# A change to a kernel

A Trainium2 kernel in raw Bass. Each change is traced through the code before it is run; then its result is given, and at the end why.

## The inputs

The reference program's inputs, by name, type and shape:

~~~text
x: float32 [32, 56, 128]
ctx_1024: float32 [32, 1500, 128]
mask_BxS2_bk0: bool [32, 1500]
L0_attn_in_proj_w: float32 [512, 128]
L0_attn_A_log: float32 [256, 16]
L0_attn_B_mat: float32 [256, 16]
L0_attn_C_mat: float32 [256, 16]
L0_attn_out_proj_w: float32 [128, 256]
L0_attn_ln_w: float32 [128]
L0_attn_ln_b: float32 [128]
L0_xattn_ln_x_g: float32 [128]
L0_xattn_ln_x_b: float32 [128]
L0_xattn_ln_l_g: float32 [128]
L0_xattn_ln_l_b: float32 [128]
L0_xattn_q_gamma: float32 [64]
L0_xattn_k_gamma: float32 [64]
L0_xattn_W_q: float32 [128, 128]
L0_xattn_W_kv: float32 [128, 256]
L0_xattn_W_out: float32 [128, 128]
L0_xattn_b_out: float32 [128]
L0_ffn_router_w: float32 [8, 128]
L0_ffn_w1: float32 [128, 1024]
L0_ffn_w2: float32 [1024, 128]
L1_attn_norm_scale: float32 [128]
L1_attn_in_proj_w: float32 [128, 512]
L1_attn_in_proj_b: float32 [512]
L1_attn_out_proj_w: float32 [256, 128]
L1_attn_out_proj_b: float32 [128]
L1_attn_dt_in_w: float32 [256, 64]
L1_attn_dt_in_b: float32 [64]
L1_attn_dt_out_w: float32 [64, 256]
L1_attn_dt_out_b: float32 [256]
L1_attn_b_proj_w: float32 [256, 16]
L1_attn_b_proj_b: float32 [16]
L1_attn_c_proj_w: float32 [256, 16]
L1_attn_c_proj_b: float32 [16]
L1_attn_conv_kernel: float32 [4, 256]
L1_attn_conv_bias: float32 [256]
L1_attn_a_log: float32 [256, 16]
L1_attn_d: float32 [256]
L1_attn_dt_bias: float32 [256]
L1_xattn_Wq: float32 [128, 128]
L1_xattn_bq: float32 [128]
L1_xattn_Wkv: float32 [128, 256]
L1_xattn_bkv: float32 [256]
L1_xattn_Wp: float32 [128, 128]
L1_xattn_bp: float32 [128]
L1_ffn_gate_weight: float32 [8, 128]
L1_ffn_e_score_correction_bias: float32 [8]
L1_ffn_gate_proj: float32 [8, 64, 128]
L1_ffn_up_proj: float32 [8, 64, 128]
L1_ffn_down_proj: float32 [8, 128, 64]
~~~

## The kernel

This version passes the check below. Parts that the changes do not touch are left out, as marked.

~~~python
from contextlib import ExitStack, contextmanager
import numpy as np
import concourse.bass as bass
from concourse import mybir
ALU = mybir.AluOpType
ACT = mybir.ActivationFunctionType
F32 = mybir.dt.float32
BF16 = mybir.dt.bfloat16
U8 = mybir.dt.uint8
AX = mybir.AxisListType.X
RMAX = bass.bass_isa.ReduceOp.max
P = 128
B, L, D = 32, 56, 128
T = B * L
T2 = 2 * L
NT = T // T2
NC = 4
CH = T // NC
BC = B // NC
TPC = NT // NC
INNER = 256
DS = 16
S2 = 1500
KP = 125
KT = S2 // KP
NX = 4
E = 8
# ... lines 28 to 30 left out
class Counted:
    def __init__(self, sem):
        self.sem, self.base = sem, 0
    def __call__(self, count):
        return self.base + count
def wait_apart(eng, sem, count, spare):
    eng.wait_ge(sem, count)
    eng.sem_inc(spare)
class Core:
    def __init__(self, nc, dram, out, ctx):
        self.nc, self.dram, self.out, self.ctx = nc, dram, out, ctx
        self.counted = {}
        self.apart = self.sem("apart")
    def sb(self, name, shape, dt=F32):
        return self.ctx.enter_context(self.nc.sbuf_tensor(name, shape, dt))
    def sem(self, name):
        return self.ctx.enter_context(self.nc.semaphore(name))
# ... lines 48 to 52 left out
def scope(core, stage):
    with ExitStack() as ctx:
        def sb(name, shape, dt=F32):
            return ctx.enter_context(core.nc.sbuf_tensor(f"{stage}_{name}", shape, dt))
        def psum(name, shape, dt=F32):
            return ctx.enter_context(core.nc.psum_tensor(f"{stage}_{name}", shape, dt))
        yield sb, psum
# ... lines 60 to 64 left out
def stage_constants(core):
    nc = core.nc
    core.ident = core.sb("ident", [P, P])
    core.ones = core.sb("ones", [P, P])
    core.eps_ln = core.sb("eps_ln", [P, 1])
    core.eps_rms = core.sb("eps_rms", [P, 1])
    core.selector = core.sb("selector", [96, 32, P], BF16)
    core.x_tm = core.sb("x_tm", [T2, NT, D])
    core.xT = core.sb("xT", [D, T])
    zeroed, loaded = core.sem("const_zeroed"), core.sem("const_loaded")
    with nc.Block() as block:
        @block.gpsimd
        def _(pool):
            pool.memset(core.ident[:, :], 0.0).then_inc(zeroed, 1)
            pool.memset(core.ones[:, :], 1.0)
            pool.memset(core.eps_ln[:, :], LN_EPS)
            pool.memset(core.eps_rms[:, :], 1e-6)
            pool.wait_ge(zeroed, 1)
            pool.affine_select(out=core.ident[:, :], in_=core.ident[:, :], compare_op=ALU.not_equal,
                               fill=1.0, base=0, pattern=[[-1, P]], channel_multiplier=1)
        @block.sync
        def _(sp):
            sp.dma_start(core.x_tm[:, :, :], core.dram["x"].rearrange("b t d -> (b t) d")
                         .rearrange("(n p) d -> p n d", p=T2)).then_inc(loaded, 16)
            sp.wait_ge(loaded, 16)
def stage_norm(core, name, project=None, factor=1.0, rms=False, gain=None, shift=None,
# ... lines 91 to 93 left out
    roots, scales, normed, turned, kept = (core.shared(s) for s in ("n_roots", "n_scales", "n_normed", "n_turned", "n_kept"))
    squared = core.shared("n_squared")
    with scope(core, name) as (sb, psum):
# ... lines 97 to 99 left out
        keep = core.x_tm if residual else sb("keep", [T2, NT, D])
# ... lines 101 to 105 left out
        with nc.Block() as block:
            @block.tensor
            def _(pe):
                for c in range(NC + 2):
# ... lines 110 to 114 left out
                    if c >= 2 and outT:
# ... lines 116 to 119 left out
                        last.then_inc(turned.sem, 1)
            @block.vector
            def _(ve):
# ... lines 123 to 142 left out
                def scale_and_offset(c):
                    tiles = slice(c * TPC, (c + 1) * TPC)
# ... lines 145 to 149 left out
                def take(c):
                    ve.wait_ge(turned.sem, turned(c + 1))
                    if gain is None:
                        ve.tensor_copy(outT(c)[0], outT(c)[1](xt[:, c, 0:CH]))
                    elif shift is None:
                        ve.tensor_scalar(outT(c)[0], outT(c)[1](xt[:, c, 0:CH]), gain, None, ALU.mult)
                    else:
                        ve.tensor_scalar(outT(c)[0], outT(c)[1](xt[:, c, 0:CH]), gain, shift, ALU.mult, ALU.add)
                for c in range(NC + 3):
                    if c < NC:
                        statistics(c)
                    if 1 <= c < NC + 1:
                        scale_and_offset(c - 1)
                    if c >= 3 and outT:
                        take(c - 3)
            @block.scalar
            def _(act):
                eps = core.eps_rms if rms else core.eps_ln
                for c in range(NC + 1):
                    if c < NC:
                        tiles = slice(c * TPC, (c + 1) * TPC)
                        if rms:
                            act.wait_ge(squared.sem, squared(2 * c + 2))
                        else:
                            act.wait_ge(moments.sem, moments(c + 1))
                        act.activation(std[:, tiles], mv[:, tiles, 1], ACT.Sqrt, bias=eps[0:T2, :]).then_inc(roots.sem, 1)
                    if c:
                        act.wait_ge(scales.sem, scales(2 * c))
                        for n in range((c - 1) * TPC, c * TPC):
                            last = act.activation(keep[:, n, :], z[:, n, :], ACT.Identity,
                                                  bias=offset[:, n:n + 1], scale=rstd[:, n:n + 1])
                        last.then_inc(normed.sem, 1)
            if final:
                @block.sync
                def _(sp):
                    rows = core.out.rearrange("b t d -> (b t) d").rearrange("(n p) d -> p n d", p=T2)
                    for c in range(NC):
                        tiles = slice(c * TPC, (c + 1) * TPC)
                        sp.wait_ge(normed.sem, normed(c + 1))
                        sp.dma_start(rows[:, tiles, :], keep[:, tiles, :]).then_inc(kept.sem, 16)
                    sp.wait_ge(kept.sem, kept(16 * NC))
        projected.base += NC if project else 0
        added.base += NC if project else 0
        stats.base += NC
        moments.base += NC
        squared.base += 2 * NC if rms else 0
        roots.base += NC
        scales.base += 2 * NC
        normed.base += NC
# ... lines 199 to 222 stand in the diff
        c_gp = sb2("c_gp", [NG, 2, P])
        cA = sb2("cA", [P, 2, NG])
        mine = sb2("mine", [P, CPG])
        a_col = sb2("a_col", [P, 1])
        with nc.Block() as block:
            @block.sync
            def _(sp):
                sp.dma_start(win[:, :], d["L0_attn_in_proj_wT"]).then_inc(loads, 16)
                sp.dma_start(lnw[:, :], d["L0_attn_ln"]).then_inc(loads, 16)
# ... lines 232 to 247 stand in the diff
                    pool.memset(mine[:, :], 1.0).then_inc(built, 1)
                    pool.memset(cexp[:, :, :], 0.0).then_inc(built, 1)
                    pool.wait_ge(built, 1)
                    pool.affine_select(out=mine[:, :], in_=mine[:, :], compare_op=ALU.is_ge, fill=0.0,
                                       base=0, pattern=[[-DS, CPG]], channel_multiplier=1).then_inc(built, 1)
                    pool.wait_ge(built, 3)
                    pool.affine_select(out=mine[:, :], in_=mine[:, :], compare_op=ALU.is_ge, fill=0.0,
# ... lines 255 to 284 stand in the diff
                        ve.tensor_tensor(eb[:, h, :, :, :].rearrange("p j i s -> p (j i) s"),
                                         over(spread[:, :].unsqueeze(2), [P, RB, DS]),
                                         over(bcol[:, h, :].unsqueeze(1), [P, RB, DS]), ALU.mult)
                    ve.wait_ge(got, 2)
                    ve.tensor_scalar(cA[:, 1, :], cA[:, 1, :], -0.01, -10.0, ALU.min, ALU.max).then_inc(got, 1)
# ... lines 290 to 352 stand in the diff
                        at = (g % (RB // CPG)) * CPG
                        last = pool.tensor_scalar(cexp[:, g, at:at + CPG], mine[:, :], cA[:, 0, g:g + 1], None, ALU.mult)
                    last.then_inc(made_cexp, 1)
                    pool.memset(selector[:, :, :], 0.0).then_inc(made_selector, 1)
                    for part in range(3):
                        pool.wait_ge(made_selector, 1 + part)
                        pool.affine_select(out=selector[:, :, :], in_=selector[:, :, :], compare_op=ALU.not_equal,
                                           fill=1.0, base=-32 * part, pattern=[[-1, 32], [0, P]],
# ... lines 361 to 455 stand in the diff
VW = DH + 1
HINV = 1.0 / D
def stage_attention(core):
    nc, d = core.nc, core.dram
    with scope(core, "b") as (sb, psum):
        mk = sb("mk", [D, D])
        mv_ext = sb("mv_ext", [D, HB, VW])
        qw = sb("qw", [D, B, QR])
        qblk = sb("qblk", [P, B, HB, L])
        klT = sb("klT", [P, T])
        vl = sb("vl", [L, B, HB, VW])
        aT = sb("aT", [HB * DH, T])
        wout = sb("wout", [HB * DH, D])
        bout = sb("bout", [T2, D])
        negmask = sb("negmask", [B, S2], BF16)
        onehot = sb("onehot", [B, B, QR], BF16)
        xc = sb("xc", [KP, NX, KT, D])
        loads = [core.sem(f"b_load{x}") for x in range(NX)]
        stage_latents(core, mk, mv_ext, qw, qblk, klT, vl, wout, bout, negmask, onehot, xc, loads)
        with scope(core, "bm") as (sb2, _):
            att = sb2("att", [P, B, DH])
            with scope(core, "bl") as (sb3, psum3):
                stage_context(core, sb3, psum3, mk, mv_ext, qw, qblk, klT, vl, att, negmask, onehot, xc, loads)
            heads_to_features(core, "bh", att, aT, None, bout)
        def project(pe, n, out):
            return pe.matmul(out, aT[:, n * T2:(n + 1) * T2], wout[:, :], start=True, stop=True)
        stage_norm(core, "bn", project=project, outT=by_batch(core.xT))
def context_in(core):
    return core.dram["ctx_1024"].rearrange("b (p k) f -> b p k f", k=KT)
def stage_latents(core, mk, mv_ext, qw, qblk, klT, vl, wout, bout, negmask, onehot, xc, ctx_loads):
    nc, d = core.nc, core.dram
    with scope(core, "bq") as (sb, psum):
        w = sb("w", [D, 3, D])
        lng = sb("lng", [D, 4])
        gam = sb("gam", [L, 2, DH])
        lT = sb("lT", [D, T])
        mask8 = sb("mask8", [B, S2], U8)
        loads = core.sem("bq_loads")
        with nc.Block() as block:
            @block.sync
            def _(sp):
# ... lines 497 to 501 left out
                sp.dma_start(wout[:, :], d["L0_xattn_W_out"]).then_inc(loads, 16)
# ... lines 503 to 506 left out
            def _(ve):
                ve.memset(qblk[:, :, :, :], 0.0)
                ve.memset(vl[:, :, :, DH:VW], 1.0)
                ve.memset(mv_ext[:, :, DH:VW], HINV)
                ve.tensor_copy(onehot[:, :, :], over(core.ident[0:B, 0:B].unsqueeze(2), [B, B, QR]))
                ve.wait_ge(loads, 8 * 16)
                ve.tensor_scalar(negmask[:, :], mask8[:, :], 1.0, -NEG, ALU.subtract, ALU.mult)
        stage_norm(core, "bln", residual=False, gain=lng[:, 2:3], shift=lng[:, 3:4], outT=by_batch(lT))
        with scope(core, "bw") as (sb2, psum2):
# ... lines 516 to 523 left out
            qT = sb2("qT", [P, T])
            ps = psum2("ps", [P, 8, 512])
            g = {s: core.sem(f"bw_{s}") for s in ("fold", "mean", "m", "qkv", "taken", "sq", "sq_last", "ss", "root", "inv", "unit",
                                                  "turned", "copied", "wide", "kept", "mkt", "mktc")}
            with nc.Block() as block:
                @block.sync
                def _(sp):
                    for n in range(NX):
                        sp.dma_start(xc[:, n, :, :], context_in(core)[n]).then_inc(ctx_loads[n], 16)
                @block.tensor
                def _(pe):
# ... lines 535 to 538 left out
                    for c in range(NC + 2):
# ... lines 540 to 545 left out
                        if c == 0:
                            pe.wait_ge(g["m"], 2)
                            pe.transpose(ps[:, 5, 0:D], mk[:, :], core.ident[:, :]).then_inc(g["mkt"], 1)
                        if c >= 2:
                            done = c - 2
                            pe.wait_ge(g["unit"], 2 * done + 3)
                            for which in range(2):
# ... lines 553 to 558 left out
                                last.then_inc(g["turned"], 1)
# ... lines 560 to 569 left out
                def _(pool):
                    pool.memset(mkT[:, :, :], 0.0).then_inc(g["mktc"], 1)
                    for c in range(NC - 1):
                        of = slice(c * BC, (c + 1) * BC)
                        pool.wait_ge(g["taken"], 2 * (c + 1) * BC)
                        pool.tensor_tensor(sq[:, of, :, :], qk[:, of, :, :], qk[:, of, :, :], ALU.mult).then_inc(g["sq"], 1)
                @block.scalar
                def _(act):
                    def root(c):
                        of = slice(c * BC, (c + 1) * BC)
                        act.wait_ge(g["ss"], c + 1)
                        act.activation(inv[:, of, :], ss[:, of, :], ACT.Sqrt, scale=1.0 / DH).then_inc(g["root"], 1)
                    for b in range(B):
                        act.wait_ge(g["qkv"], b + 1)
                        act.activation(qk[:, b, :, :], ps[0:L, 1 + b % 4, 0:2 * D].rearrange("p (k d) -> p k d", d=DH),
                                       ACT.Copy).then_inc(g["taken"], 1)
                        act.activation(vl[:, b, :, 0:DH], ps[0:L, 1 + b % 4, 2 * D:3 * D].rearrange("p (h d) -> p h d", d=DH),
                                       ACT.Copy).then_inc(g["taken"], 1)
                        if b == BC - 1:
                            act.wait_ge(g["mkt"], 1)
                            act.wait_ge(g["mktc"], 1)
                            for h in range(HB):
                                rows = slice(h * DH, (h + 1) * DH)
                                act.activation(mkT[rows, h, :], ps[rows, 5, 0:D], ACT.Copy).then_inc(g["mktc"], 1)
# ... lines 594 to 599 left out
                    for n in range(HB * NC):
                        c, h = n // HB, n % HB
                        act.wait_ge(g["wide"], n + 1)
                        act.activation(qw[:, c * BC:(c + 1) * BC, h * L:(h + 1) * L],
                                       ps[:, 1 + n % 4, 0:CH].rearrange("p (b t) -> p b t", t=L), ACT.Copy).then_inc(g["kept"], 1)
                @block.vector
                def _(ve):
# ... lines 607 to 616 left out
                    def sums(c):
                        of = slice(c * BC, (c + 1) * BC)
                        if c < NC - 1:
                            ve.wait_ge(g["sq"], c + 1)
                        else:
                            ve.wait_ge(g["sq_last"], 1)
                        ve.tensor_reduce(ss[:, of, :], sq[:, of, :, :], AX, ALU.add).then_inc(g["ss"], 1)
                    def unit(c):
                        of = slice(c * BC, (c + 1) * BC)
                        ve.wait_ge(g["root"], c + 1)
                        ve.tensor_scalar(inv[:, of, :], inv[:, of, :], 1e-8, None, ALU.max).then_inc(g["inv"], 1)
                        ve.wait_ge(g["inv"], 2 * c + 1)
                        ve.reciprocal(inv[:, of, :], inv[:, of, :]).then_inc(g["inv"], 1)
# ... lines 630 to 635 left out
                    def keep(c):
                        ve.wait_ge(g["turned"], 2 * c + 1)
                        src = ps[:, 6, 0:CH]
                        ve.tensor_copy(qT[:, c * CH:(c + 1) * CH], src)
                        for h in range(HB):
                            rows = slice(h * DH, (h + 1) * DH)
# ... lines 642 to 644 left out
                        ve.wait_ge(g["turned"], 2 * c + 2)
# ... lines 646 to 654 left out
def stage_context(core, sb, psum, mk, mv_ext, qw, qblk, klT, vl, att, negmask, onehot, xc, ctx_loads):
# ... lines 656 to 658 left out
    KS = KT // SUB
# ... lines 660 to 685 left out
    def run(eng, step, steps=STEPS):
# ... lines 687 to 701 left out
    with nc.Block() as block:
        @block.sync
        def _(sp):
            def load(n, k):
                sp.wait_ge(s["mix"], n - NX + 1)
                sp.dma_start(xc[:, k % NX, :, :], ctx_dram[bass.ds(n, 1)].rearrange("a p k f -> p (a k) f")
                             if not isinstance(n, int) else ctx_dram[n]).then_inc(ctx_loads[k % NX], 16)
            with sp.Fori(0, (B - NX) // NX) as i:
                for j in range(NX):
                    load(i * NX + (NX + j), j)
        @block.gpsimd
        def _(pool):
# ... lines 714 to 720 left out
            def step(n, k):
# ... lines 722 to 727 left out
                if a_part(k):
                    wait_apart(pool, s["shift"], 2 * n + 2, core.apart)
# ... lines 730 to 733 left out
                if b_part(k):
# ... lines 735 to 737 left out
                    wait_apart(pool, s["top"], n, core.apart)
# ... lines 739 to 741 left out
        def _(ve):
# ... lines 743 to 747 left out
            def step(n, k):
# ... lines 749 to 758 left out
                if a_part(k):
                    wait_apart(ve, s["stats"], n + 1, core.apart)
# ... lines 761 to 763 left out
                if d_part(k):
                    ve.wait_ge(s["rden"], n - 2)
                    for h in range(HB):
                        rows = slice(h * DH, h * DH + L)
# ... lines 768 to 806 left out
        def _(act):
            load_tables(nc, act, LN_EXP_TABLES)
            def roots(n, buf):
# ... lines 810 to 812 left out
                act.activation(rstd[:, buf, :], rstd[:, buf, :], ACT.Exp, scale=-0.5).then_inc(s["rstd"], 1)
            def step(n, k):
                if a_part(k) and k == 0:
                    act.wait_ge(s["const"], 7)
                if b_part(k):
                    buf = (k - 1) % 2
                    act.activation(kl[:, buf, :], klT[:, bass.ds((n - 1) * L, L)], ACT.Copy).then_inc(s["kl"], 1)
                    for u in range(SUB + 1):
                        if u < SUB:
                            act.wait_ge(s["turned"], n * SUB - SUB + u + 1)
                            act.activation(xcT[:, buf, u * KS * KP:(u + 1) * KS * KP], pX[:, (k - 1 + u) % 2, 0:KS * KP],
                                           ACT.Copy).then_inc(s["xcT"], 1)
# ... lines 825 to 835 left out
                if a_part(k):
                    wait_apart(act, s["shift"], 2 * n + 2, core.apart)
# ... lines 838 to 844 left out
                if b_part(k):
                    act.wait_ge(s["floor"], n)
                    act.activation(inv[:, buf, :, :], ss[:, buf, :, :], ACT.Ln, scale=1.0 / DH).then_inc(s["lninv"], 1)
                    act.wait_ge(s["lninv"], n)
                    act.activation(inv[:, buf, :, :], inv[:, buf, :, :], ACT.Exp, scale=-0.5).then_inc(s["inv"], 1)
                if c_part(k):
# ... lines 851 to 855 left out
                    act.activation(mixT[:, :].rearrange("p (h q) -> p h q", h=HB)[:, :, 0:L],
                                   pO[:, mix_at].rearrange("p (h q) -> p h q", h=HB), ACT.Copy).then_inc(s["mixT"], 1)
            run(act, step)
        @block.tensor
        def _(pe):
# ... lines 861 to 866 left out
            def step(n, k):
                if b_part(k):
# ... lines 869 to 872 left out
                    def turn(u):
# ... lines 874 to 878 left out
                        last.then_inc(s["turned"], 1)
                    def keys(u):
# ... lines 881 to 883 left out
                        for r in range(KS):
                            at = slice((u * KS + r) * KP, (u * KS + r + 1) * KP)
# ... lines 886 to 927 left out
def rank_below(ve, s, values, earlier, lots, rank, n, limit, out):
    shape = [T2, NT, n, n]
    other, own = over(values.unsqueeze(2), shape), over(values.unsqueeze(3), shape)
    ve.tensor_tensor(lots[0], other, own, ALU.is_gt).then_inc(s.sem, 1)
# ... lines 932 to 942 left out
def stage_router(core, name, weights_T, bias, groups, parts, beside):
    nc = core.nc
    with scope(core, name) as (sb, psum):
# ... lines 946 to 959 left out
        loads, built, logits, probs, cut, turned = (core.sem(f"{name}_{x}") for x in ("loads", "built", "logits", "probs", "cut", "turned"))
        chain = core.shared("router_chain")
        with nc.Block() as block:
            @block.sync
            def _(sp):
                sp.dma_start(wr[:, :], weights_T).then_inc(loads, 16)
                if bias is not None:
                    sp.dma_start(bias_row[:, :], bias.partition_broadcast(T2)).then_inc(loads, 16)
                beside["sync"](sp)
            @block.gpsimd
            def _(pool):
                pool.memset(earlier[:, :, :], 1.0).then_inc(built, 1)
                pool.wait_ge(built, 1)
                pool.affine_select(out=earlier[:, :, :], in_=earlier[:, :, :], compare_op=ALU.is_ge, fill=0.0,
                                   base=-1, pattern=[[1, E], [-1, E]], channel_multiplier=0).then_inc(built, 1)
# ... lines 975 to 992 left out
            def _(act):
                act.wait_ge(logits, 1)
                act.activation(prob[:, :, :], ps[0:T2, 4, 0:NT * E].rearrange("p (n e) -> p n e", e=E),
                               ACT.Sigmoid).then_inc(probs, 1)
                beside["scalar"](act)
                for c in range(NC):
                    act.wait_ge(turned, c + 1)
                    act.activation(parts[:, c * CH:(c + 1) * CH], ps[0:96, c, 0:CH], ACT.Copy)
# ... lines 1001 to 1048 left out
def stage_experts0(core):
    nc, d = core.nc, core.dram
    with scope(core, "f0") as (sb, psum):
# ... lines 1052 to 1056 left out
        loads, up, rects, wide, weighted = (core.sem(f"f0_{x}") for x in ("loads", "up", "rects", "wide", "weighted"))
# ... lines 1058 to 1088 left out
            def _(pe):
                for n in range(NC * E):
                    c, e, _ = unit(n)
                    if n >= 4:
                        pe.wait_ge(weighted, n - 3)
                    pe.matmul(pw[:, n % 4, 0:CH], core.selector[:, e, :], parts[:, c * CH:(c + 1) * CH], start=True,
                              stop=True).then_inc(wide, 1)
            @block.vector
            def _(ve):
                for n in range(NC * E):
                    ve.wait_ge(wide, n + 1)
                    ve.tensor_tensor(unit(n)[2], unit(n)[2], pw[:, n % 4, 0:CH], ALU.mult).then_inc(weighted, 1)
        def project(pe, n, out):
            for e in range(E):
                last = pe.matmul(out, hidden[:, e, n * T2:(n + 1) * T2], w2[:, e, :], start=(e == 0), stop=(e == E - 1))
            return last
        stage_norm(core, "f0n", project=project, outT=None)
def stage_experts1(core):
    nc, d = core.nc, core.dram
    PR = E // 2
    half = P // 2
    def both(r):
        return core.selector[:, :, :].rearrange("k r m -> k (r m)")[:, r * P + half:(r + 1) * P + half]
    with scope(core, "f1") as (sb, psum):
# ... lines 1113 to 1117 left out
        gate = sb("gate", [P, 2, CH])
        pg = psum("pg", [P, 2, 512])
        pu = psum("pu", [P, 1, 512])
        loads, gates, ups, opened, taken, mixed, wide, weighted = (
            core.sem(f"f1_{x}") for x in ("loads", "gates", "ups", "opened", "taken", "mixed", "wide", "weighted"))
# ... lines 1123 to 1158 left out
            def _(pe):
                for n in range(NC * PR):
                    c, e, _ = unit(n)
                    if n >= 4:
                        pe.wait_ge(weighted, n - 3)
                    pe.matmul(pw[:, n % 4, 0:CH], both(2 * e), parts[:, c * CH:(c + 1) * CH], start=True,
                              stop=True).then_inc(wide, 1)
            @block.vector
            def _(ve):
                for n in range(NC * PR):
                    ve.wait_ge(wide, n + 1)
                    ve.tensor_tensor(unit(n)[2], unit(n)[2], pw[:, n % 4, 0:CH], ALU.mult).then_inc(weighted, 1)
        def project(pe, n, out):
            for e in range(PR):
                last = pe.matmul(out, hidden[:, e, n * T2:(n + 1) * T2], wd[:, e, :], start=(e == 0), stop=(e == PR - 1))
            return last
        stage_norm(core, "f1n", project=project, final=True)
def stage_mamba(core):
# ... lines 1177 to 1179 left out
    with scope(core, "m") as (sb, psum):
# ... lines 1181 to 1186 left out
        wout = sb("wout", [P, H2, D])
        bout = sb("bout", [T2, D])
        BIAS_U, BIAS_Z, CONV_B, DT_B, DT_B2, SKIP, TAP = 0, 1, 2, 3, 4, 5, 6
        with scope(core, "mi") as (sb2, _):
            xnT = sb2("xnT", [D, T])
            scale = sb2("scale", [D, 1])
            win = sb2("win", [D, 2 * INNER])
# ... lines 1194 to 1201 left out
                def _(ve):
                    ve.memset(wbc[:, :, :], 0.0)
# ... lines 1204 to 1216 left out
            with nc.Block() as block:
                @block.sync
                def _(sp):
                    for p in range(3):
                        for k, w in enumerate(("b", "c")):
                            at = slice(32 * p + DS * k, 32 * p + DS * (k + 1))
                            sp.dma_start(wbc[:, :, at], d[f"L1_attn_{w}_proj_w"].rearrange("(h p) s -> p h s", p=P)).then_inc(loads, 16)
                            sp.dma_start(bcb[at, :], d[f"L1_attn_{w}_proj_b"].rearrange("(p a) -> p a", a=1)).then_inc(loads, 16)
                    sp.wait_ge(loads, 21 * 16)
# ... lines 1226 to 1242 left out
            with scope(core, "mip") as (_, psum2), nc.Block() as block:
                ps = psum2("ps", [P, 8, 512])
                @block.gpsimd
                def _(pool):
                    pool.tensor_scalar(bout[:, :], bout[:, :], 0.5, None, ALU.mult).then_inc(s["bias"], 1)
                    pool.wait_ge(s["bias"], 1)
                    pool.tensor_tensor(core.x_tm[:, :, :], core.x_tm[:, :, :], over(bout[:, :].unsqueeze(1), [T2, NT, D]),
                                       ALU.add)
# ... lines 1251 to 1276 left out
                def _(act):
# ... lines 1278 to 1301 left out
                    for h in range(H2):
                        act.wait_ge(s["low_e"], h + 1)
                        for m, (scale_of, _, out) in enumerate(quadratics):
                            act.activation(out[:, h, :], e1[:, h, :], ACT.Square, bias=roots[:, m:m + 1],
                                           scale=scale_of).then_inc(s["squares"], 1)
# ... lines 1307 to 1359 left out
        gT = sb("gT", [P, H2, T])
# ... lines 1361 to 1486 left out
        def project(pe, n, out):
            for h in range(H2):
                last = pe.matmul(out, gT[:, h, n * T2:(n + 1) * T2], wout[:, h, :], start=(h == 0), stop=(h == H2 - 1))
            return last
# ... lines 1491 to 1502 left out
LP = 64
# ... lines 1504 to 1509 left out
        def _(pe):
            for b in range(B):
                g, r = b // 4, b % 4
                if g >= 2 and r == 0:
                    pe.wait_ge(took.sem, took(2 * (g - 1)))
                last = pe.transpose(ps[0:64, g % 2, r * P:(r + 1) * P], att[:, b, :], core.ident[:, :])
                if r == 3:
                    last.then_inc(moved.sem, 1)
        @block.gpsimd
        def _(pool):
            pool.tensor_tensor(core.x_tm[:, :, :], core.x_tm[:, :, :], over(out_bias[:, :].unsqueeze(1), [T2, NT, D]), ALU.add)
# ... lines 1521 to 1555 left out
            loads, built, pre, got = (core.sem(f"cl_{x}") for x in ("loads", "built", "pre", "got"))
# ... lines 1557 to 1559 left out
                def _(sp):
                    for dst, src in ((wqkv[:, 0, :], d["L1_xattn_Wq"]), (wqkv[:, 1:3, :], d["L1_xattn_Wkv"].rearrange("i (k o) -> i k o", k=2)),
                                     (bqk[:, :], d["L1_xattn_bqk"]), (cT[:, :], d["ctx_headT"]),
                                     (wp[:, :], d["L1_xattn_Wp_split"]), (bv[:, :], d["L1_xattn_bv_split"]),
                                     (bp[:, :], d["L1_xattn_bp"].partition_broadcast(T2))):
                        sp.dma_start(dst, src).then_inc(loads, 16)
                    sp.wait_ge(loads, 7 * 16)
# ... lines 1567 to 1721 left out
        def project(pe, n, out):
            return pe.matmul(out, aT[:, n * T2:(n + 1) * T2], wp[:, :], start=True, stop=True)
# ... lines 1724 to 1726 left out
        core = Core(nc, dram, out, ctx)
# ... lines 1728 to 1763 left out
    inputs = {k: np.asarray(v) for k, v in inputs.items()}
# ... lines 1765 to 1775 left out
~~~

## The check

Each version is built for the chip and then run in the instruction-level simulator with its race detector on. The run must end, and the outputs must be finite and agree with the reference within bounds. A version can fail by a data race, a semaphore race, a deadlock, NaN or inf, wrong values, a read of memory that it has not written, or a refusal by the build. The simulator fills memory that was never written with NaN and refuses most reads of bytes that still belong to an earlier tile.

## Change 1, to the kernel above

~~~diff
--- before.py
+++ after.py
@@ -199,24 +199,32 @@
         turned.base += NC if outT else 0
 def by_batch(xT):
     return lambda c: (xT[:, c * CH:(c + 1) * CH], lambda ap: ap)
-GB = 4
-NB = INNER * DS // P // GB
+NG = INNER * DS // P
+CPG = P // DS
+RB = 32
+TC = 4
+NCH = L // TC
+RC = 3
+W = NG * B
+def pair_of_chunks(c):
+    other = NCH - 1 - c
+    return slice(c, other + 1, other - c) if c < other else slice(c, other - 1 if other else None, other - c)
 def stage_scan(core):
     nc, d = core.nc, core.dram
-    NG = INNER * DS // P
-    CPG = P // DS
     with scope(core, "l0s") as (sb, psum):
         xnT = sb("xnT", [D, L, B])
-        yT = sb("yT", [P, 2, L, B])
+        gT = sb("gT", [P, 2, T])
+        wout = sb("wout", [P, 2, D])
         win = sb("win", [D, 2 * INNER])
         lnw = sb("lnw", [D, 2])
         loads, loads2 = core.sem("l0s_loads"), core.sem("l0r_loads")
         scan_scope = ExitStack()
         sb2, _ = scan_scope.enter_context(scope(core, "l0r"))
-        u = sb2("u", [P, 2, L, 2, GB * B])
-        RB = 32
+        u = sb2("u", [P, RC, TC, 2, W])
+        yT = sb2("yT", [P, 2, NCH, TC * B])
+        gate = sb2("gate", [P, 2, NCH, TC * B])
         xs = sb2("xs", [P, 2, L, B])
-        eb = sb2("eb", [P, 2, 4, CPG, DS])
+        eb = sb2("eb", [P, 2, RB // CPG, CPG, DS])
         cexp = sb2("cexp", [P, NG, RB])
         bcol = sb2("bcol", [P, 2, DS])
         spread = sb2("spread", [P, RB])
@@ -232,16 +240,20 @@
                 sp.dma_start(bcol[:, :, :], d["L0_attn_B_mat"].rearrange("(h p) s -> p h s", p=P)).then_inc(loads2, 16)
                 sp.dma_start(c_gp[:, 0, :], d["L0_attn_C_mat"].rearrange("(g i) s -> g (i s)", i=CPG)).then_inc(loads2, 16)
                 sp.dma_start(c_gp[:, 1, :], d["L0_attn_A_log"].rearrange("(g i) s -> g (i s)", i=CPG)).then_inc(loads2, 16)
+                sp.dma_start(wout[:, :, :], d["L0_attn_out_proj_wT"].rearrange("(h p) d -> p h d", p=P)).then_inc(loads2, 16)
                 sp.wait_ge(loads, 32)
         stage_norm(core, "l0n", residual=False, gain=lnw[:, 0:1], shift=lnw[:, 1:2],
                    outT=lambda c: (xnT[:, :, c * BC:(c + 1) * BC].rearrange("p t b -> p b t"),
                                    lambda ap: ap.rearrange("p (b t) -> p b t", t=L)))
         with scan_scope, scope(core, "l0rp") as (_, psum2):
             pu = psum2("pu", [P, 4, 512])
-            py = psum2("py", [P, 4, 512])
-            built, turned, got, spreads, x_made = (core.sem(f"l0r_{s}") for s in ("built", "turned", "got", "spreads", "x_made"))
-            step_done, u_made, filled_outer, filled_middle = (core.sem(f"l0r_{s}") for s in ("step", "u_made", "outer", "middle"))
-            y_read, y_taken = (core.sem(f"l0r_{s}") for s in ("y_read", "y_taken"))
+            py = psum2("py", [P, 2, 512])
+            pg = psum2("pg", [P, 2, 512])
+            built, turned, got, spreads = (core.sem(f"l0r_{s}") for s in ("built", "turned", "got", "spreads"))
+            made_selector, made_cexp = core.sem("l0r_selector"), core.sem("l0r_cexp")
+            step_done, u_made, filled = (core.sem(f"l0r_{s}") for s in ("step", "u_made", "filled"))
+            y_made, y_taken, y_gated = (core.sem(f"l0r_{s}") for s in ("y_made", "y_taken", "y_gated"))
+            x_made, x_kept = core.sem("l0r_x_made"), core.sem("l0r_x_kept")
             with nc.Block() as block:
                 @block.gpsimd
                 def _(pool):
@@ -255,30 +267,18 @@
                                        base=DS - 1, pattern=[[DS, CPG]], channel_multiplier=-1).then_inc(built, 1)
                 @block.tensor
                 def _(pe):
-                    pe.wait_ge(loads2, 48)
+                    pe.wait_ge(loads2, 64)
                     for k in range(2):
                         pe.transpose(pu[:, 0, k * NG:(k + 1) * NG], c_gp[:, k, :], core.ident[0:NG, 0:NG]).then_inc(turned, 1)
-                    for h in range(2):
-                        for c in range(NC):
-                            bank = py[:, c, 0:CH] if h == 0 else pu[:, c, 0:CH]
-                            if h and c == 0:
-                                pe.wait_ge(got, 2)
-                            pe.matmul(bank, win[:, h * P:(h + 1) * P], xnT[:, c * 14:(c + 1) * 14, :],
-                                      start=True, stop=True).then_inc(x_made, 1)
                 @block.scalar
                 def _(act):
                     act.wait_ge(turned, 2)
                     act.activation(cA[:, 0, :], pu[:, 0, 0:NG], ACT.Copy).then_inc(got, 1)
                     act.activation(cA[:, 1, :], pu[:, 0, NG:2 * NG], ACT.Exp).then_inc(got, 1)
-                    for k in range(2 * NC):
-                        h, c = k // NC, k % NC
-                        act.wait_ge(x_made, k + 1)
-                        bank = py[:, c, 0:CH] if h == 0 else pu[:, c, 0:CH]
-                        act.activation(xs[:, h, c * 14:(c + 1) * 14, :], bank.rearrange("p (t b) -> p t b", b=B), ACT.Copy)
                 @block.vector
                 def _(ve):
-                    ve.wait_ge(loads2, 48)
-                    ve.tensor_reduce(spread[:, :], core.ident[:, :].rearrange("p (q c) -> p c q", q=4), AX,
+                    ve.wait_ge(loads2, 64)
+                    ve.tensor_reduce(spread[:, :], core.ident[:, :].rearrange("p (q c) -> p c q", q=P // RB), AX,
                                      ALU.add).then_inc(spreads, 1)
                     ve.wait_ge(spreads, 1)
                     for h in range(2):
@@ -290,63 +290,77 @@
                     ve.wait_ge(got, 3)
                     ve.tensor_reduce(a_col[:, :], cA[:, 1, :], AX, ALU.min, negate=True)
             selector = core.selector
-            made_selector, made_cexp = core.sem("l0r_selector"), core.sem("l0r_cexp")
-            per_block = 2 * 2 * (L - 1) + 2
-            QT = L // NC
-            middle, outer = (1, 2), (0, 3)
-            filled = {middle: filled_middle, outer: filled_outer}
-            copies = 2 * 2 * GB
-            def fill_order(k):
-                return (outer, middle) if k == 0 else (middle, outer)
-            read_of = [(filled[quarters], k * copies + 2 * (i + 1))
-                       for k in range(NB) for quarters in fill_order(k) for i in range(2 * GB)]
-            def scanned(k, step):
-                return k * per_block + 2 + 4 * step
-            def half_done(k):
-                return k % (NB // 2) == NB // 2 - 1
-            def group(k, gl):
-                return (k // (NB // 2)) * (NG // 2) + gl * (NB // 2) + k % (NB // 2)
+            half_way = NCH // 2
+            WAVES = 4
+            FILLS = WAVES * 4
+            def scanned(t):
+                return 2 + 4 * t
+            def wave(w):
+                return w // 2, 2 * (w % 2)
+            quarters = [(h, q) for q in (0, 3) for h in range(2)] + [(h, q) for q in (1, 2) for h in range(2)]
+            def projection(k):
+                h, q = quarters[k] if k < 8 else ((k - 8) // NC, (k - 8) % NC)
+                bank = (pg, pg, py, py)[k % 4][:, k % 2, 0:CH] if k < 8 else pg[:, k % 2, 0:CH]
+                return h, q, bank
             with nc.Block() as block:
                 @block.tensor
                 def _(pe):
-                    def inputs_of(k, quarters, n):
-                        half = k // (NB // 2)
-                        for c in quarters:
-                            for gl in range(GB):
-                                if n >= 4:
-                                    pe.wait_ge(*read_of[n - 4])
-                                rows = slice(gl * RB, (gl + 1) * RB)
-                                pe.matmul(pu[:, n % 4, 0:CH], eb[rows, half, k % (NB // 2), :, :],
-                                          xs[rows, half, c * QT:(c + 1) * QT, :], start=True, stop=True).then_inc(u_made, 1)
-                                n += 1
-                        return n
-                    def sums_of(k, c):
-                        pe.wait_ge(step_done, scanned(k, (c + 1) * QT - 1))
-                        for r in range(2):
-                            bank = NC - 1 - c if r else c
-                            for gl in range(GB):
-                                h = u[:, k % 2, c * QT:(c + 1) * QT, r, gl * B:(gl + 1) * B]
-                                last = pe.matmul(py[gl * RB:(gl + 1) * RB, bank, 0:CH], cexp[:, group(k, gl), :],
-                                                 h[:, ::-1, :] if r else h,
-                                                 start=(k % (NB // 2) == 0 and c < 2), stop=(half_done(k) and c >= 2))
-                        return last
-                    n_u = 0
-                    for k in range(2):
-                        for quarters in fill_order(k):
-                            n_u = inputs_of(k, quarters, n_u)
-                    for k in range(NB):
-                        if k == 0:
+                    def project(k):
+                        h, q, bank = projection(k)
+                        if 4 <= k < 8:
+                            pe.wait_ge(x_kept, k - 3)
+                        elif k >= 8:
+                            pe.wait_ge(x_kept, k - 1)
+                        at = (h if k < 8 else 2 + h) * P
+                        pe.matmul(bank, win[:, at:at + P], xnT[:, q * 14:(q + 1) * 14, :], start=True,
+                                  stop=True).then_inc(x_made, 1)
+                    def inputs(c):
+                        for w in range(WAVES):
+                            half, j0 = wave(w)
+                            for j in range(2):
+                                for gl in range(4):
+                                    n = c * FILLS + w * 4 + gl
+                                    if j == 0 and n >= 4:
+                                        pe.wait_ge(filled, n - 3)
+                                    rows = slice(gl * RB, (gl + 1) * RB)
+                                    out = pu[:, gl, :].rearrange("p (t r j b) -> p j r t b", t=TC, r=2, j=2)[:, j]
+                                    x = xs[rows, half, :, :].rearrange("p (c t) b -> p c t b", t=TC)[:, pair_of_chunks(c)]
+                                    last = pe.matmul(out, eb[rows, half, j0 + j, :, :], x, start=True, stop=True)
+                                    if j == 1:
+                                        last.then_inc(u_made, 1)
+                    def sums(c):
+                        bank = c % 2
+                        pe.wait_ge(step_done, scanned(c * TC + TC - 1))
+                        if c == 0:
                             pe.wait_ge(made_cexp, 1)
-                        if k == NB // 2:
-                            pe.wait_ge(y_taken, NC)
-                        sums_of(k, 0)
-                        sums_of(k, 1)
-                        sums_of(k, 2).then_inc(y_read, 1)
-                        if k + 2 < NB:
-                            n_u = inputs_of(k + 2, middle, n_u)
-                        sums_of(k, 3).then_inc(y_read, 1)
-                        if k + 2 < NB:
-                            n_u = inputs_of(k + 2, outer, n_u)
+                        if half_way + 2 <= c:
+                            pe.wait_ge(y_gated, 2 * (c - 1 - half_way))
+                        elif c >= 2:
+                            pe.wait_ge(y_taken, c - 1)
+                        if c >= half_way:
+                            pe.wait_ge(y_taken, NCH - c)
+                            pe.matmul(py[:, bank, :], core.ident[:, :], yT[:, :, pair_of_chunks(c), :], start=True, stop=False)
+                        for half in range(2):
+                            for j in range(4):
+                                for gl in range(4):
+                                    g = half * (NG // 2) + gl * 4 + j
+                                    h = u[:, c % RC, :, :, g * B:(g + 1) * B].rearrange("p t r b -> p r t b")
+                                    out = py[gl * RB:(gl + 1) * RB, bank, half * 2 * TC * B:(half + 1) * 2 * TC * B]
+                                    last = pe.matmul(out, cexp[:, g, :], h, start=(c < half_way and j == 0), stop=(j == 3))
+                        last.then_inc(y_made, 1)
+                    for k in range(4):
+                        project(k)
+                    inputs(0)
+                    for k in range(4, 8):
+                        project(k)
+                    inputs(1)
+                    inputs(2)
+                    for k in range(8, 16):
+                        project(k)
+                    for c in range(NCH):
+                        sums(c)
+                        if c + RC < NCH:
+                            inputs(c + RC)
                 @block.gpsimd
                 def _(pool):
                     for g in range(NG):
@@ -361,95 +375,77 @@
                                            channel_multiplier=1).then_inc(made_selector, 1)
                 @block.scalar
                 def _(act):
-                    def fill(k, quarters, n):
-                        for c in quarters:
-                            for gl in range(GB):
+                    def keep(k):
+                        h, q, bank = projection(k)
+                        act.wait_ge(x_made, k + 1)
+                        to = (xs if k < 8 else gate)[:, h].rearrange("p a b -> p (a b)")[:, q * CH:(q + 1) * CH]
+                        act.activation(to, bank, ACT.Copy if k < 8 else ACT.Silu).then_inc(x_kept, 1)
+                    def fill(c):
+                        if c >= RC:
+                            act.wait_ge(y_made, c - RC + 1)
+                            act.wait_ge(step_done, scanned((c - RC + 1) * TC))
+                        for w in range(WAVES):
+                            half, j0 = wave(w)
+                            for gl in range(4):
+                                n = c * FILLS + w * 4 + gl
                                 act.wait_ge(u_made, n + 1)
-                                src = pu[:, n % 4, 0:CH].rearrange("p (t b) -> p t b", b=B)
-                                at = slice(gl * B, (gl + 1) * B)
-                                t0 = c * QT
-                                act.activation(u[:, k % 2, t0:t0 + QT, 0, at], src, ACT.Copy).then_inc(filled[quarters], 1)
-                                back = u[:, k % 2, L - t0 - QT:L - t0, 1, at][:, ::-1, :]
-                                act.activation(back, src, ACT.Copy).then_inc(filled[quarters], 1)
-                                n += 1
-                        return n
-                    def keep_sums(half, quarters):
-                        for c in quarters:
-                            act.activation(yT[:, half, c * QT:(c + 1) * QT, :],
-                                           py[:, c, 0:CH].rearrange("p (t b) -> p t b", b=B),
-                                           ACT.Copy, scale=0.5).then_inc(y_taken, 1)
-                    n = 0
-                    for k in range(2):
-                        for quarters in fill_order(k):
-                            n = fill(k, quarters, n)
-                    for k in range(NB):
-                        for m, quarters in enumerate((middle, outer)):
-                            act.wait_ge(y_read, 2 * k + m + 1)
-                            if half_done(k):
-                                keep_sums(k // (NB // 2), quarters)
-                            if k + 2 < NB:
-                                if m == 0:
-                                    act.wait_ge(step_done, scanned(k, 3 * QT))
-                                n = fill(k + 2, quarters, n)
+                                at = (half * (NG // 2) + gl * 4 + j0) * B
+                                act.activation(u[:, c % RC, :, :, at:at + 2 * B].rearrange("p t r x -> p (t r) x"),
+                                               pu[:, gl, :].rearrange("p (a x) -> p a x", x=2 * B),
+                                               ACT.Copy).then_inc(filled, 1)
+                    for k in range(4):
+                        keep(k)
+                    fill(0)
+                    for k in range(4, 8):
+                        keep(k)
+                    fill(1)
+                    fill(2)
+                    for k in range(8, 16):
+                        keep(k)
+                    for c in range(NCH):
+                        if c < half_way:
+                            act.wait_ge(y_made, c + 1)
+                            act.activation(yT[:, :, pair_of_chunks(c), :],
+                                           py[:, c % 2, :].rearrange("p (h r x) -> p h r x", h=2, r=2), ACT.Copy).then_inc(y_taken, 1)
+                        if c + RC < NCH:
+                            fill(c + RC)
                 @block.vector
                 def _(ve):
-                    w = GB * B
-                    with ve.Fori(0, NB // 2) as pair:
-                        for m in range(2):
-                            wait_apart(ve, filled_outer, pair * (2 * copies) + (m + 1) * copies, core.apart)
-                            x = u[:, m].rearrange("p t r x -> p t (r x)")
+                    def state(c, i, r):
+                        return u[:, c % RC, TC - 1 - i if r else i, r, :]
+                    def gated(c):
+                        ve.wait_ge(y_made, c + 1)
+                        for half in range(2):
+                            of = slice(half * 2 * TC * B, (half + 1) * 2 * TC * B)
+                            to = gT[:, half, :].rearrange("p (b c t) -> p c t b", t=TC, b=B)[:, pair_of_chunks(c)]
+                            ve.scalar_tensor_tensor(to, py[:, c % 2, of].rearrange("p (r t b) -> p r t b", r=2, t=TC), 0.5,
+                                                    gate[:, half, pair_of_chunks(c), :].rearrange("p r (t b) -> p r t b", b=B),
+                                                    ALU.mult, ALU.mult).then_inc(y_gated, 1)
+                    for c in range(NCH):
+                        ve.wait_ge(filled, (c + 1) * FILLS)
+                        if c == half_way:
+                            ve.wait_ge(x_kept, 16)
+                        for i in range(TC):
+                            t = c * TC + i
                             for r in range(2):
-                                first = x[:, 0, r * w:(r + 1) * w]
-                                ve.tensor_scalar(first, first, 10.0, -10.0, ALU.min, ALU.max).then_inc(step_done, 1)
-                            base = scanned(m, 0)
-                            for t in range(1, L):
-                                if t == QT:
-                                    wait_apart(ve, filled_middle, pair * (2 * copies) + (m + 1) * copies, core.apart)
-                                for r in range(2):
-                                    prev, cur = (x[:, t - 1 + i, r * w:(r + 1) * w] for i in range(2))
-                                    ve.wait_ge(step_done, pair * (2 * per_block) + (base + 4 * (t - 1) + r - 1))
-                                    ve.scalar_tensor_tensor(cur, prev, a_col[:, :], cur, ALU.mult,
+                                if t:
+                                    ve.wait_ge(step_done, scanned(t - 1) + r - 1)
+                                    prev = state(c, i - 1, r) if i else state(c - 1, TC - 1, r)
+                                    ve.scalar_tensor_tensor(state(c, i, r), prev, a_col[:, :], state(c, i, r), ALU.mult,
                                                             ALU.add).then_inc(step_done, 1)
-                                for r in range(2):
-                                    cur = x[:, t, r * w:(r + 1) * w]
-                                    ve.wait_ge(step_done, pair * (2 * per_block) + (base + 4 * (t - 1) + r + 1))
-                                    ve.tensor_scalar(cur, cur, 10.0, -10.0, ALU.min, ALU.max).then_inc(step_done, 1)
-        with scope(core, "l0g") as (sb2, psum2):
-            gate = sb2("gate", [P, 2, T])
-            gT = sb2("gT", [P, 2, T])
-            wout = sb2("wout", [P, 2, D])
-            made, opened, wl = (core.sem(f"l0g_{s}") for s in ("made", "opened", "loads"))
-            with scope(core, "l0gp") as (_, psum3), nc.Block() as block:
-                pg = psum3("pg", [P, 8, 512])
-                @block.sync
-                def _(sp):
-                    sp.dma_start(wout[:, :, :], d["L0_attn_out_proj_wT"].rearrange("(h p) d -> p h d", p=P)).then_inc(wl, 16)
-                    sp.wait_ge(wl, 16)
-                @block.tensor
-                def _(pe):
-                    for h in range(2):
-                        for c in range(NC):
-                            pe.matmul(pg[:, h * NC + c, 0:CH], win[:, INNER + h * P:INNER + (h + 1) * P],
-                                      xnT[:, c * 14:(c + 1) * 14, :], start=True, stop=True).then_inc(made, 1)
-                @block.scalar
-                def _(act):
-                    for k in range(2 * NC):
-                        act.wait_ge(made, k + 1)
-                        act.activation(gate[:, k // NC, (k % NC) * CH:(k % NC + 1) * CH], pg[:, k, 0:CH],
-                                       ACT.Silu).then_inc(opened, 1)
-                @block.vector
-                def _(ve):
-                    for k in range(2 * NC):
-                        h, c = k // NC, k % NC
-                        ve.wait_ge(opened, k + 1)
-                        ve.tensor_tensor(gT[:, h, :].rearrange("p (b t) -> p t b", t=L)[:, c * 14:(c + 1) * 14, :],
-                                         yT[:, h, c * 14:(c + 1) * 14, :],
-                                         gate[:, h, c * CH:(c + 1) * CH].rearrange("p (t b) -> p t b", b=B), ALU.mult)
-            def project(pe, n, out):
-                for h in range(2):
-                    last = pe.matmul(out, gT[:, h, n * T2:(n + 1) * T2], wout[:, h, :], start=(h == 0), stop=(h == 1))
-                return last
-            stage_norm(core, "l0p", project=project, outT=by_batch(core.xT))
+                            for r in range(2):
+                                if t:
+                                    ve.wait_ge(step_done, scanned(t - 1) + r + 1)
+                                ve.tensor_scalar(state(c, i, r), state(c, i, r), 10.0, -10.0, ALU.min,
+                                                 ALU.max).then_inc(step_done, 1)
+                        if c > half_way:
+                            gated(c - 1)
+                    gated(NCH - 1)
+        def project(pe, n, out):
+            for h in range(2):
+                last = pe.matmul(out, gT[:, h, n * T2:(n + 1) * T2], wout[:, h, :], start=(h == 0), stop=(h == 1))
+            return last
+        stage_norm(core, "l0p", project=project, outT=by_batch(core.xT))
 HB, DH = 2, 64
 QR = HB * L
 QP = HB * DH
~~~

### Trace

1. The hunks, in order.
   - Hunk 1: module constants `NG`=32, `CPG`=8, `RB`=32, `TC`=4, `NCH`=14, `RC`=3, `W`=1024, and `pair_of_chunks`. `gT` and `wout` move to scope l0s. `u` becomes `[P, 3, 4, 2, 1024]`; `yT` and `gate` become `[P, 2, 14, 128]` in l0r.
   - Hunk 2: `wout` DMA on `loads2`; PSUM `pu` 4 banks, `py` 2, `pg` 2; new semaphores.
   - Hunk 3: waits on `loads2` become 64. The projections into `xs` leave the setup block on both PE and ACT.
   - Hunk 4: the main block is rewritten on PE: `project`, `inputs`, `sums`.
   - Hunk 5: ACT becomes `keep`, `fill` and the `yT` copies. The vector scan is unrolled and gating moves into `gated`. Block l0g is removed.

2. Space while `l0n` runs, in bytes.
   - `u` is 3*4*2*1024*4 = 98304. `yT`, `gate`, `gT` and `xs` are 14336 each, 57344 together.
   - `xnT` 7168, `win` 2048, `wout` 1024, `eb` 4096, `cexp` 4096, and `c_gp`, `cA`, `mine`, `bcol`, `spread` 1568.
   - Core: `x_tm` 8192, `xT` 7168, `selector` 8192, `ident` and `ones` 1024.
   - Sum 200224; `keep` in `stage_norm` adds 8192, giving 208416 before small statistics. Against about 212992 this fits by some 4 KiB, if `z` has no buffer of its own. The lines defining `z` are left out. PSUM is 4+2+2 = 8 banks, exactly full.

3. DMA counts. Does 64 match? `bcol`, two `c_gp` rows and `wout` make four DMAs, 4*16 = 64. PE and VE both wait for the full 64.

4. Projection banks. `quarters` is (0,0),(1,0),(0,3),(1,3),(0,1),(1,1),(0,2),(1,2).
   - k=0..3 use pg0, pg1, py0, py1 with no wait.
   - k=4 reuses pg0 after `x_kept` 1, and k=7 reuses py1 after 4.
   - k=8 reuses pg0, last read by keep(4), and waits for 7. k=9 waits for 8, k=15 for 14, whose bank was last read by keep(13). Every reuse is covered.

5. Who writes `xs` before the first `inputs`? In the old code `xs` was filled in the setup block, and the main block followed. Now its only writer is ACT: `act.activation(to, bank, ACT.Copy if k < 8 else ACT.Silu).then_inc(x_kept, 1)`, inside the same block as the reader.
   - PE runs `for k in range(4): project(k)` and then `inputs(0)`.
   - Inside `project`, the `x_kept` waits begin at `4 <= k < 8`, so k=0..3 wait for nothing.
   - In `inputs(0)`, w=0 gives half 0, j0=0. For j=0, gl=0..3, n=0..3, and the wait is `if j == 0 and n >= 4: pe.wait_ge(filled, n - 3)`, which is skipped. For j=1 the condition is false as well.
   - So eight matmuls read `xs[rows, half, :, :]...[:, pair_of_chunks(c)]` with no wait at all. `pair_of_chunks(0)` = slice(0, 14, 13) selects chunks 0 and 13, times 0..3 and 52..55, written by keep(0) (quarter 0, half 0) and keep(2) (quarter 3, half 0).
   - Could another edge order them? PE increments `x_made` and ACT waits on it, which orders project before keep, not keep before inputs. The printed PE block has no other wait ahead of these eight matmuls. The Trainium skill's architecture page says that engines run independent streams synchronized only through semaphores, so ACT's write and PE's read stand unordered.

6. How far does the gap extend? At w=1, n=4 PE waits for `filled` ≥ 1. ACT reaches fill(0) only after keep(0..3), and the `filled` increment follows them on its in-order queue. From there the quarter 0 and 3 data is ordered. inputs(1) uses chunks 1 and 12, inputs(2) chunks 2 and 11, still in quarters 0 and 3. inputs(3) needs quarter 1 (times 12..15), and project(9) has waited for 8 by then. Only the first eight matmuls are exposed.

7. Would the exposed read find unwritten bytes? keep(0) and keep(2) start once their projections finish, while PE still has project(3) of 448 fp32 columns to run. The data may be there in time by luck, so a race report is firmer than a NaN or never-written read.

8. `pu` accumulation. j=0 and j=1 both use `start=True` in one bank on disjoint columns. The Trainium skill's PSUM page says that `first_mm` clears bits over the bank and not the data; neither group accumulates further, so this holds. Each bank's reuse waits for `filled` n-3, the fill of n-4.

9. `py` in `sums`. For c<7, `start` is true at j=0 for each quadrant; half 1's start comes after half 0's group has ended in that quadrant. For c≥7 the `ident` matmul starts all quadrants and half 0's matmuls add. Bank reuse: c=2 waits `y_taken` 1; c=8 waits 7 (c=6's copy); c=9 waits `y_gated` 2 (`gated(7)`); c=13 waits 10 (`gated(11)`). These close.

10. `u` ring. fill(3) overwrites slot 0 after `y_made` 1 and `step_done` ≥ scanned(4) = 18. Chunk 0's last state is read at t=4, which is within that count. fill(13) waits `y_made` 11 and scanned(44). Step counts: t=0 yields 2, each later t yields 4, agreeing with `scanned`. VE at chunk 1 needs `filled` 32, produced before fill(3), so there is no cycle.

11. `gate` and gating. VE waits `x_kept` 16 at c=7, before `gated(7)` at c=8. Chunk order for c=13 is slice(13, None, -13), i.e. 13 then 0, as the r order requires. `gated` has one PSUM and one SBUF tensor input, which is legal. ACT no longer touches `py` after c=6.

12. Weighing. The one fault found is the missing order between ACT's keep(0), keep(2) and PE's first eight input matmuls on `xs`. It is on every schedule as an unordered pair and comes at the very start of the main block, before any scan result. A never-written read is possible only if PE outruns ACT. The space margin is the remaining uncertainty and rests on left-out lines. The forecast is a data race on `xs`.

Verdict before the run: it fails with a data race (chance of passing: 5 in 100).

### Result

The version was refused by the build.

~~~text
AssertionError: scalar_tensor_tensor: out lowers to [[3584, 128], [-4, 2], [1, 4], [56, 32]], which has 3 free dimensions of more than one element; the compiler back end takes at most two besides the partition dimension (contiguous dimensions merge: slice or rearrange the operand so that they do, or issue one scalar_tensor_tensor per outer index) (the compiler back end: "ScalarTensorTensor instruction requires 2D or 3D inputs")
  line 1726, in program: stage(core)
  line 412, in stage_scan: @block.vector
  line 442, in _: gated(c - 1)
  line 421, in gated: ve.scalar_tensor_tensor(to, py[:, c % 2, of].rearrange("p (r t b) -> p r t b", r=2, t=TC), 0.5,
~~~

## Why change 1 failed

Another version passed the same check. Against the failing version:

~~~diff
--- before.py
+++ after.py
@@ -273,7 +273,7 @@
                 @block.scalar
                 def _(act):
                     act.wait_ge(turned, 2)
-                    act.activation(cA[:, 0, :], pu[:, 0, 0:NG], ACT.Copy).then_inc(got, 1)
+                    act.activation(cA[:, 0, :], pu[:, 0, 0:NG], ACT.Copy, scale=0.5).then_inc(got, 1)
                     act.activation(cA[:, 1, :], pu[:, 0, NG:2 * NG], ACT.Exp).then_inc(got, 1)
                 @block.vector
                 def _(ve):
@@ -315,6 +315,8 @@
                         pe.matmul(bank, win[:, at:at + P], xnT[:, q * 14:(q + 1) * 14, :], start=True,
                                   stop=True).then_inc(x_made, 1)
                     def inputs(c):
+                        if c in (0, RC):
+                            pe.wait_ge(x_kept, 8 if c else 4)
                         for w in range(WAVES):
                             half, j0 = wave(w)
                             for j in range(2):
@@ -346,7 +348,8 @@
                                     g = half * (NG // 2) + gl * 4 + j
                                     h = u[:, c % RC, :, :, g * B:(g + 1) * B].rearrange("p t r b -> p r t b")
                                     out = py[gl * RB:(gl + 1) * RB, bank, half * 2 * TC * B:(half + 1) * 2 * TC * B]
-                                    last = pe.matmul(out, cexp[:, g, :], h, start=(c < half_way and j == 0), stop=(j == 3))
+                                    last = pe.matmul(out, cexp[:, g, :], h, start=(c < half_way and j == 0),
+                                                     stop=(j == 3 and (c < half_way or half == 1)))
                         last.then_inc(y_made, 1)
                     for k in range(4):
                         project(k)
@@ -418,9 +421,9 @@
                         for half in range(2):
                             of = slice(half * 2 * TC * B, (half + 1) * 2 * TC * B)
                             to = gT[:, half, :].rearrange("p (b c t) -> p c t b", t=TC, b=B)[:, pair_of_chunks(c)]
-                            ve.scalar_tensor_tensor(to, py[:, c % 2, of].rearrange("p (r t b) -> p r t b", r=2, t=TC), 0.5,
-                                                    gate[:, half, pair_of_chunks(c), :].rearrange("p r (t b) -> p r t b", b=B),
-                                                    ALU.mult, ALU.mult).then_inc(y_gated, 1)
+                            ve.tensor_tensor(to, py[:, c % 2, of].rearrange("p (r t b) -> p r t b", r=2, t=TC),
+                                             gate[:, half, pair_of_chunks(c), :].rearrange("p r (t b) -> p r t b", b=B),
+                                             ALU.mult).then_inc(y_gated, 1)
                     for c in range(NCH):
                         ve.wait_ge(filled, (c + 1) * FILLS)
                         if c == half_way:
~~~

The message gives both the rule and the operand. A `scalar_tensor_tensor` operand may keep at most two free dimensions of more than one element once contiguous ones merge. The output is `gT[:, half, :].rearrange("p (b c t) -> p c t b", t=TC, b=B)[:, pair_of_chunks(c)]`. In `(b c t)` with `TC`=4 and `NCH`=14, t steps 1, c steps 4 and b steps 56.

`gated` is first called at c=8 as `gated(7)`. There `other`=6, so the slice is `slice(7, 5, -1)`, chunks 7 and 6, with step -4. The pattern is [-4, 2], [1, 4], [56, 32]. No neighbours merge: a run of 32 elements at step 56 does not join a step of 1, and four elements at step 1 do not join a step of -4. Three dimensions remain.

The inputs pass that count: the `py` slice is contiguous, and the `gate` view's t and b merge into 128 elements. Only `to` breaks the rule.

The repair replaces the call with `ve.tensor_tensor(..., ALU.mult)`, which built with the same three-dimensional `to`. That form has no scalar, so the factor 0.5 moves to `ACT.Copy, scale=0.5` on `cA[:, 0, :]`, from which `cexp` is made. The sums are linear in `cexp`, so the result keeps its factor. This cures the refusal.

On a chip. The build refuses this version, so no program exists and nothing reaches a chip.

The trace in hindsight. Step 11 went wrong. It judged `ve.scalar_tensor_tensor(to, py[:, c % 2, of]...` by memory alone, "one PSUM and one SBUF tensor input, which is legal", and never lowered `to`. It assumed that any rearranged view suits this instruction. The printed `"p (b c t) -> p c t b"`, sliced by `pair_of_chunks(7)`, gives steps -4, 1 and 56 with counts 2, 4 and 32, and that shows three dimensions before any run. The limit of two comes from the message. The removed code used a `tensor_tensor` for the gating, so the instruction was new to this place.

The race of steps 5 and 6 still follows from the code: nothing orders the first eight reads of `xs` after `keep(0)` and `keep(2)`. It was not run, because the build stopped first. The passing version does not have it: `pe.wait_ge(x_kept, 8 if c else 4)` holds `inputs(0)` until four keeps are done. Step 12 therefore ranked a run-time fault first with a build check left unmade.

To carry over. When a change moves a multiply into `scalar_tensor_tensor` with a rearranged or stepped operand, write out each operand's steps and counts, merge what is contiguous, and check that at most two free dimensions remain. Do this before ranking any run-time fault.
